# A change to a kernel

A Trainium2 kernel in Tile for eight cores. Each change is traced through the code before it is run; then its result is given, and at the end why.

## The inputs

From the reference program:

~~~python
kernel_name = 'mk_xattn_seq_d1_seqx_r2_4d67ff'
~~~

The reference program's inputs, by name, type and shape, before any split over the cores:

~~~text
x: bfloat16 [8, 224, 512]
ctx_1024: bfloat16 [8, 750, 512]
L0_xattn_Wq: bfloat16 [512, 512]
L0_xattn_bq: bfloat16 [512]
L0_xattn_Wk: bfloat16 [512, 512]
L0_xattn_bk: bfloat16 [512]
L0_xattn_Wv: bfloat16 [512, 512]
L0_xattn_bv: bfloat16 [512]
L0_xattn_Wo: bfloat16 [512, 512]
L0_xattn_bo: bfloat16 [512]
L0_xattn_gamma: bfloat16 [512]
L0_xattn_beta: bfloat16 [512]
~~~

## The kernel

This version passes the check below.

~~~python
import numpy as np
from concourse import mybir
import concourse.bass as bass
from concourse.replica_groups import get_dma_mask_from_physical, logical_to_physical_core_id
from concourse.libnrt import PhysicalAddress
BF = mybir.dt.bfloat16
F32 = mybir.dt.float32
ACT = mybir.ActivationFunctionType
ALU = mybir.AluOpType
B8 = ("core_a", "core_b", "hbm")
def input_shard_spec():
    return {"x": (B8, None, None), "ctx_1024": (B8, None, None)}
def kernel(tc, ins, outs):
    nc = tc.nc
    x, ctx = ins["x"], ins["ctx_1024"]
    out = outs[0]
    Wq, Wk, Wv, Wo = (ins["L0_xattn_W" + n] for n in "qkvo")
    bq, bk, bv, bo = (ins["L0_xattn_b" + n] for n in "qkvo")
    gamma, beta = ins["L0_xattn_gamma"], ins["L0_xattn_beta"]
    H, D, NK, KT = 16, 32, 750, 6
    QO, QN = (0, 128), (128, 96)
    OVER = KT * 128 - NK
    PIECES = ((0, 0, 256), (0, 256, 512), (1, 0, 256), (1, 256, 512))
    ZMAX = 1e18
    MK = 4
    SLOT = 2304
    SCALE = 1.0 / float(np.sqrt(np.float32(D)))
    with (
        tc.tile_pool(name="sb", bufs=1) as sb,
        tc.tile_pool(name="work", bufs=2) as wk,
        tc.tile_pool(name="psS", bufs=3, space=bass.MemoryType.PSUM) as psS,
        tc.tile_pool(name="psP", bufs=2, space=bass.MemoryType.PSUM) as psP,
    ):
        c2 = ctx[:, :, :].rearrange("b s d -> (b s) d")
        x2 = x[:, :, :].rearrange("b s d -> (b s) d")
        cT = sb.tile([128, 4, KT * 128], BF, name="cT")
        xT = sb.tile([128, 4, 224], BF, name="xT")
        WT = {n: sb.tile([128, 4, 512], BF, name="WT" + n) for n in "qkvo"}
        xin = sb.tile([128, 2, 512], BF, name="xin")
        w0 = {n: sb.tile([128, 512], BF, name="w0" + n) for n in "qk"}
        brow = sb.tile([8, 128], BF, name="brow")
        for i, bb in enumerate((bq, bk)):
            nc.gpsimd.dma_start(out=brow[4 * i : 4 * i + 4, :], in_=bb[:].rearrange("(t p) -> t p", p=128))
        nc.sync.dma_start(out=w0["k"][:], in_=Wk[0:128, :])
        nc.scalar.dma_start(out=xin[:, 0, :], in_=x2[0:128, :])
        nc.scalar.dma_start(out=xin[0:96, 1, :], in_=x2[128:224, :])
        nc.sync.dma_start(out=w0["q"][:], in_=Wq[0:128, :])
        for i, lo in enumerate((0, 256, NK - 256)):
            nc.sync.dma_start_transpose(out=cT[:, :, 256 * i : 256 * i + 256], in_=c2[lo : lo + 256, :])
        nc.sync.dma_start_transpose(out=WT["k"][:, :, 128:512], in_=Wk[128:512, :])
        nc.sync.dma_start_transpose(out=WT["q"][:, :, 128:512], in_=Wq[128:512, :])
        nc.sync.dma_start_transpose(out=WT["v"][:], in_=Wv[:, :])
        nc.sync.dma_start(out=xin[96:97, 1, :], in_=bo[:].unsqueeze(0))
        bvb = sb.tile([128, 512], BF, name="bvb")
        gab = sb.tile([128, 512], BF, name="gab")
        beb = sb.tile([128, 512], BF, name="beb")
        nc.sync.dma_start(out=bvb[:], in_=bv[:].partition_broadcast(128))
        nc.sync.dma_start_transpose(out=WT["o"][:], in_=Wo[:, :])
        nc.sync.dma_start(out=gab[:], in_=gamma[:].partition_broadcast(128))
        nc.sync.dma_start(out=beb[:], in_=beta[:].partition_broadcast(128))
        nc.scalar.preload_act_table_set("natural_log_exp_and_others")
        warm = sb.tile([128, 512], BF, name="warm")
        nc.vector.memset(warm[:], 0.0)
        ident = sb.tile([128, 128], BF, name="ident")
        nc.gpsimd.memset(ident[:], 0.0)
        nc.gpsimd.affine_select(
            out=ident[:], in_=ident[:], compare_op=ALU.not_equal, fill=1.0, base=0,
            pattern=[[-1, 128]], channel_multiplier=1,
        )
        idb = sb.tile([97, 96], BF, name="idb")
        nc.gpsimd.tensor_copy(idb[0:96, :], ident[0:96, 0:96])
        nc.gpsimd.memset(idb[96:97, :], 1.0)
        bor = sb.tile([128, 512], BF, name="bor")
        e0 = sb.tile([128, 128], BF, name="e0")
        nc.gpsimd.memset(bor[:], 0.0)
        nc.gpsimd.memset(e0[:], 0.0)
        nc.gpsimd.memset(e0[0:1, :], 1.0)
        nc.gpsimd.dma_start(out=bor[0:1, :], in_=bo[:].unsqueeze(0))
        ones = sb.tile([128, 2, 32], BF, name="ones")
        nc.vector.memset(ones[:], 1.0)
        nc.vector.memset(ones[0:OVER, 1, :], 0.0)
        every = [sb.tile([n, 8, 512], BF, name=f"every{c}") for c, n in enumerate(QN)]
        Va = sb.tile([128, KT, 512], BF, name="Va")
        P = sb.tile([128, 4 * KT, 4, 224], BF, name="P")
        KTt = sb.tile([128, 4, KT * 128], BF, name="KTt")
        QT = sb.tile([128, 4, 224], BF, name="QT")
        bias = sb.tile([128, 8], F32, name="bias")
        epst = sb.tile([128, 1], F32, name="epst")
        nc.vector.memset(epst[:], 1e-5)
        L = sb.tile([128, 4, 224], F32, name="L")
        cs = sb.tile([128, 6], F32, name="cs")
        okc = sb.tile([128, 6], BF, name="okc")
        fl = sb.tile([1, 2], mybir.dt.int32, name="fl")
        OT = sb.tile([128, 4, 224], BF, name="OT")
        wps = psP.tile([128, 512], F32, name="mm")
        for i in range(5):
            nc.tensor.matmul(wps[:], warm[:, 0:128], warm[:], start=True, stop=True)
        def t_x():
            ps = psP.tile([128, 4, 224], BF, name="mm")
            for a in range(2):
                n = QN[a]
                for c in range(4):
                    nc.tensor.transpose(
                        ps[:, c, QO[a] : QO[a] + n], xin[0:n, a, c * 128 : (c + 1) * 128], ident[0:n, 0:n]
                    )
            nc.vector.tensor_copy(xT[:, 0:2, :], ps[:, 0:2, :])
            nc.scalar.copy(xT[:, 2:4, :], ps[:, 2:4, :])
        def t_w0(n):
            ps = psP.tile([128, 4, 128], BF, name="mm")
            for c in range(4):
                nc.tensor.transpose(ps[:, c, :], w0[n][:, c * 128 : (c + 1) * 128], ident[:])
            nc.vector.tensor_copy(WT[n][:, :, 0:128], ps[:])
        def t_bias():
            ps = psP.tile([128, 16], BF, name="mm")
            nc.tensor.transpose(ps[:, 0:8], brow[:], ident[0:8, 0:8])
            nc.vector.tensor_copy(bias[:], ps[:, 0:8])
        def q_proj(m):
            ps = psP.tile([128, 224], F32, name="mm")
            for c in range(4):
                nc.tensor.matmul(
                    ps[:], WT["q"][:, c, m * 128 : (m + 1) * 128], xT[:, c, :], start=(c == 0), stop=(c == 3)
                )
                yield 224
            if m == 0:
                nc.scalar.activation(QT[:, m, :], ps[:], ACT.Identity, bias=bias[:, m : m + 1])
            else:
                nc.vector.tensor_scalar(QT[:, m, :], ps[:], bias[:, m : m + 1], None, ALU.add)
        def k_proj(m, lo, n):
            ps = psP.tile([128, n], F32, name="mm")
            ks = slice(lo, lo + n)
            for c in range(4):
                nc.tensor.matmul(
                    ps[:], WT["k"][:, c, m * 128 : (m + 1) * 128], cT[:, c, ks], start=(c == 0), stop=(c == 3)
                )
                yield n
            nc.vector.tensor_scalar(KTt[:, m, ks], ps[:], bias[:, 4 + m : 5 + m], None, ALU.add)
        def v_proj(kt):
            ps = psP.tile([128, 512], F32, name="mm")
            for c in range(4):
                nc.tensor.matmul(
                    ps[:], cT[:, c, kt * 128 : (kt + 1) * 128], WT["v"][:, c, :], start=(c == 0), stop=(c == 3)
                )
                yield 512
            nc.vector.tensor_tensor(Va[:, kt, :], ps[:], bvb[:], ALU.add)
            if kt == MK:
                nc.gpsimd.memset(Va[0:OVER, kt, :], 0.0)
        def s_unit(lo, hi, o=0, n=224):
            k = hi - lo
            ps = [psS.tile([128, 2, 512], F32, name="S") for _ in range(2)]
            for i in range(lo, hi):
                m, kt = divmod(i, KT)
                for j in range(4):
                    r = slice(32 * j, 32 * j + 32)
                    nc.tensor.matmul(
                        ps[j // 2][:, j % 2, (i - lo) * n : (i - lo + 1) * n],
                        KTt[r, m, kt * 128 : (kt + 1) * 128],
                        QT[r, m, o : o + n],
                        start=True,
                        stop=True,
                    )
            for h in range(2):
                nc.scalar.activation(
                    P[:, lo:hi, 2 * h : 2 * h + 2, o : o + n].rearrange("p i j q -> p j i q"),
                    ps[h][:, :, 0 : k * n].rearrange("p j (i q) -> p j i q", q=n),
                    ACT.Exp,
                    scale=SCALE,
                )
        def pv(m0, ch):
            n, o = QN[ch], QO[ch]
            acc = psP.tile([128, 2, 2, n], F32, name="mm")
            for m in (m0, m0 + 1):
                passes = [(0, kt) for kt in range(KT)] + [(1, None), (1, MK)]
                for i, (z, kt) in enumerate(passes):
                    for j in range(4):
                        h = 4 * m + j
                        p = P[:, m * KT + kt, j, o : o + n] if kt is not None else Zs[m][:, j, o : o + n]
                        nc.tensor.matmul(
                            acc[32 * j : 32 * j + 32, m - m0, z, :],
                            ones[:, int(kt == MK), :] if z else Va[:, kt, 32 * h : 32 * h + 32],
                            p,
                            start=(i == 0),
                            stop=(kt == KT - 1 or i == len(passes) - 1),
                            skip_group_check=True,
                        )
                    yield n
            mm, qs = slice(m0, m0 + 2), slice(o, o + n)
            R = wk.tile([128, 2, 128], F32, name="R")
            nc.scalar.activation(L[:, mm, qs], acc[:, :, 1, :], ACT.Ln)
            nc.scalar.activation(
                R[:, :, 0:n], L[:, mm, qs], ACT.Exp, scale=-1.0, accum_out=cs[:, 3 * ch + m0 // 2 : 3 * ch + m0 // 2 + 1]
            )
            nc.vector.tensor_tensor(OT[:, mm, qs], acc[:, :, 0, :], R[:, :, 0:n], ALU.mult)
        Zs, Zb = [[sb.tile([128, 4, 224], BF, name=f"z{n}{m}") for m in range(4)] for n in "sb"]
        def z_sum(U):
            def add(eng, z, m, a, b, qs):
                p = [P[:, m * KT + t, :, qs] if isinstance(t, int) else t[:, :, qs] for t in (a, b)]
                eng.tensor_tensor(z[:, :, qs], p[0], p[1], ALU.add)
            V, G = nc.vector, nc.gpsimd
            if U < 8:
                for m in range(2):
                    k = U - 3 * m
                    if k == 2:
                        add(V, Zs[m], m, 0, 1, slice(0, 224))
                        add(G, Zb[m], m, 2, 3, slice(0, 224))
                    elif k == 3:
                        add(G, Zb[m], m, Zb[m], 5, slice(0, 224))
                    elif k == 4:
                        add(V, Zs[m], m, Zs[m], Zb[m], slice(0, 224))
            for ch in range(2):
                k, qs = U - 6 - 3 * ch, slice(QO[ch], QO[ch] + QN[ch])
                if k == 1:
                    add(V, Zs[2], 2, 0, 1, qs)
                    add(G, Zb[2], 2, 2, 3, qs)
                elif k == 2:
                    add(G, Zb[3], 3, 0, 1, qs)
                    add(G, Zb[2], 2, Zb[2], 5, qs)
                elif k == 3:
                    add(V, Zs[2], 2, Zs[2], Zb[2], qs)
                    add(V, Zs[3], 3, 2, 3, qs)
                    add(G, Zb[3], 3, Zb[3], 5, qs)
                elif k == 4:
                    add(V, Zs[3], 3, Zs[3], Zb[3], qs)
        zs = {}
        ys = [sb.tile([n, 512], BF, name=f"y{c}") for c, n in enumerate(QN)]
        def out_proj(ch, ms, first=False, last=False):
            n, o = QN[ch], QO[ch]
            if first:
                zs[ch] = psS.tile([128, 2, 512], F32, name="S")
            halves = [(zs[ch][0:n, f, 0:256], slice(256 * f, 256 * f + 256)) for f in range(2)]
            if first:
                for z, c in halves:
                    if ch == 0:
                        nc.tensor.matmul(z, ident[:], xin[:, 0, c], start=True, stop=False)
                        yield 256
                        nc.tensor.matmul(z, e0[:], bor[:, c], start=False, stop=False)
                    else:
                        nc.tensor.matmul(z, idb[:], xin[0:97, 1, c], start=True, stop=False)
                    yield 256
            for z, c in halves:
                for m in ms:
                    nc.tensor.matmul(
                        z, OT[:, m, o : o + n], WT["o"][:, m, c], start=False, stop=(last and m == ms[-1])
                    )
                    yield 256
        def check_sums(ch):
            o, n = QO[ch], QN[ch]
            c = slice(3 * ch, 3 * ch + 3)
            junk = wk.tile([128, 4, 128], BF, name="junk")
            nc.scalar.activation(junk[:, :, 0:n], L[:, :, o : o + n], ACT.Exp, accum_out=cs[:, 3 * ch + 2 : 3 * ch + 3])
            nc.vector.tensor_scalar(okc[:, c], cs[:, c], ZMAX, None, ALU.is_le)
        def flag(ch):
            if ch == 0:
                counts.append(psS.tile([128, 2, 512], F32, name="S"))
            count = counts[0][0:1, ch, 0:1]
            k = 3 * ch + 3
            for i in range(k):
                nc.tensor.matmul(count, ones[:, 0, 0:1], okc[:, i : i + 1], start=(i == 0), stop=(i == k - 1))
            return lambda: nc.vector.tensor_scalar(fl[:, ch : ch + 1], count, 128.0 * k, None, ALU.is_lt)
        counts = []
        def layernorm(ch, between=lambda: None):
            n = QN[ch]
            z = zs[ch][0:n, :, 0:256]
            st = wk.tile([128, 2, 6], F32, name="st")
            mv = wk.tile([128, 2], F32, name="mv")
            rs = wk.tile([128, 1], F32, name="rs")
            t = wk.tile([128, 512], F32, name="t")
            for f in range(2):
                nc.vector.bn_stats(st[0:n, f], z[:, f])
            nc.vector.bn_aggr(mv[0:n], st[0:n])
            between()
            for f in range(2):
                c = slice(256 * f, 256 * f + 256)
                nc.vector.scalar_tensor_tensor(t[0:n, c], z[:, f], mv[0:n, 0:1], gab[0:n, c], ALU.subtract, ALU.mult)
            yield
            nc.scalar.activation(rs[0:n], mv[0:n, 1:2], ACT.Ln, bias=epst[0:n])
            nc.scalar.activation(rs[0:n], rs[0:n], ACT.Exp, scale=-0.5)
            y = ys[ch]
            for _, a, b in (p for p in PIECES if p[0] == ch):
                nc.vector.scalar_tensor_tensor(y[:, a:b], t[0:n, a:b], rs[0:n], beb[0:n, a:b], ALU.mult, ALU.add)
        E = mybir.EngineType
        def run(g):
            for _ in g:
                pass
        def chain(*gs):
            for g in gs:
                yield from g
        def fill(g, budget):
            while budget > 0:
                c = next(g, None)
                if c is None:
                    return
                budget -= c
        with tc.manual_schedule(engines={E.PE, E.Activation, E.DVE, E.Pool}):
            t_w0("k")
            t_x()
            t_w0("q")
            t_bias()
            run(k_proj(0, 0, 256))
            run(q_proj(0))
            order = [k_proj(0, 256, 256), k_proj(0, 512, 256), k_proj(1, 0, 384), k_proj(1, 384, 384), q_proj(1)]
            order += [k_proj(2, 0, 384), k_proj(2, 384, 384), q_proj(2), k_proj(3, 0, 384), q_proj(3)]
            order += [k_proj(3, 384, 384)] + [v_proj(kt) for kt in range(KT)]
            order += [pv(0, 0), pv(2, 0)]
            g = chain(*order)
            units = [(2 * i, 2 * i + 2, 0, 224) for i in range(6)]
            units += [(lo, lo + 4, QO[c], QN[c]) for c in range(2) for lo in (12, 16, 20)]
            for U, unit in enumerate(units):
                s_unit(*unit)
                fill(g, SLOT if U else 2048)
                z_sum(U)
                if U == 8:
                    for e in every:
                        nc.gpsimd.memset(e[:, 0, 0:2], 0.0)
            run(g)
            z_sum(12)
            check_sums(0)
            z_sum(13)
            g = pv(0, 1)
            run(out_proj(0, [], first=True))
            fill(g, 4 * 96)
            run(out_proj(0, [0, 1]))
            fill(g, 4 * 96)
            run(out_proj(0, [2, 3], last=True))
            count = flag(0)
            fill(g, 8 * 96)
            g2 = pv(2, 1)
            fill(g2, 16 * 96)
            norm = layernorm(0, count)
            next(norm)
            run(g)
            run(g2)
            run(norm)
            check_sums(1)
            run(out_proj(1, [0, 1], first=True))
            run(out_proj(1, [2, 3], last=True))
            run(layernorm(1, flag(1)))
        def softmax_with_max():
            for ch in range(2):
                n, o = QN[ch], QO[ch]
                for m in range(4):
                    acc = psP.tile([128, 128], F32, name="mm")
                    for j in range(4):
                        h = 4 * m + j
                        r = slice(32 * j, 32 * j + 32)
                        s = psS.tile([128, 2, 512], F32, name="S")
                        for hf in range(2):
                            nc.tensor.matmul(
                                s[0:n, hf, 0:384], QT[r, m, o : o + n], KTt[r, m, 384 * hf : 384 * hf + 384],
                                start=True, stop=True,
                            )
                        p = wk.tile([128, KT, 128], BF, name="slowp")
                        pt = wk.tile([128, KT, 128], BF, name="slowpt")
                        mx = wk.tile([128, 2], F32, name="slowm")
                        nc.vector.reduce_max(mx[0:n, 0:1], s[0:n, :, 0:384], axis=mybir.AxisListType.XY)
                        nc.vector.tensor_scalar(mx[0:n, 0:1], mx[0:n, 0:1], -SCALE, None, ALU.mult)
                        pf = p[0:n].rearrange("q t k -> q (t k)")
                        nc.scalar.activation(
                            pf.rearrange("q (f k) -> q f k", f=2), s[0:n, :, 0:384], ACT.Exp, bias=mx[0:n, 0:1], scale=SCALE
                        )
                        nc.vector.memset(p[0:n, MK, 0:OVER], 0.0)
                        nc.vector.reduce_sum(mx[0:n, 1:2], pf, axis=mybir.AxisListType.X)
                        nc.vector.reciprocal(mx[0:n, 1:2], mx[0:n, 1:2])
                        nc.vector.tensor_scalar(pf, pf, mx[0:n, 1:2], None, ALU.mult)
                        tp = psS.tile([128, KT, 128], BF, name="S")
                        for kt in range(KT):
                            nc.tensor.transpose(tp[:, kt, 0:n], p[0:n, kt, :], ident[0:n, 0:n])
                        nc.vector.tensor_copy(pt[:, :, 0:n], tp[:, :, 0:n])
                        for kt in range(KT):
                            nc.tensor.matmul(
                                acc[r, 0:n], Va[:, kt, 32 * h : 32 * h + 32], pt[:, kt, 0:n],
                                start=(kt == 0), stop=(kt == KT - 1),
                            )
                    nc.vector.tensor_copy(OT[:, m, o : o + n], acc[:, 0:n])
                run(out_proj(ch, [0, 1, 2, 3], first=True, last=True))
                run(layernorm(ch))
        groups = [list(range(8))]
        with tc.collective(replica_groups=groups, shared_outs=[e[:] for e in every], sems=len(PIECES)) as cc:
            def arms(engines):
                for arm in tc.SwitchCoreId(engines, n=128):
                    base = arm.logical - arm.logical % 8
                    yield arm.logical % 8, [logical_to_physical_core_id(base + r) for r in range(8)]
            def send(i, rank, phys):
                ch, a, b = PIECES[i]
                to = PhysicalAddress.from_phys(phys[0])
                cc.remote_dma(
                    every[ch][:, rank, a:b], ys[ch][:, a:b], remote_sem=cc.sems[i], pid=to.pnc, routing_id=to.rid,
                    dma_engine_mask=get_dma_mask_from_physical(phys[rank], phys[0]),
                )
            def own_rows(eng, ch):
                eng.dma_start(out=out[0, QO[ch] : QO[ch] + QN[ch], :], in_=ys[ch][:])
            def receive(i, phys):
                ch, a, b = PIECES[i]
                total = sum(get_dma_mask_from_physical(p, phys[0]).bit_count() for p in phys[1:])
                cc.wait_inc(cc.sems[i], total, acquire=[every[ch][:, :, a:b]])
                nc.sync.dma_start(
                    out=out[1:8, QO[ch] : QO[ch] + QN[ch], a:b].rearrange("r p f -> p r f"), in_=every[ch][:, 1:8, a:b]
                )
            def load_flag(ch, engines):
                return nc.values_load(fl[0:1, ch : ch + 1], engines=engines, min_val=0, max_val=1)
            slow0 = load_flag(0, (E.Pool,))
            for rank, phys in arms([E.Pool, E.SP, E.Activation]):
                if rank == 0:
                    own_rows(nc.sync, 0)
                    own_rows(nc.scalar, 1)
                    cc.wait_entry_barrier(synchronizes=[e[:] for e in every])
                    for i in range(len(PIECES)):
                        receive(i, phys)
                else:
                    with tc.If(slow0 == 0):
                        cc.rebase()
                        send(0, rank, phys)
                        send(1, rank, phys)
                        with tc.If(load_flag(1, (E.Pool,)) == 0):
                            send(2, rank, phys)
                            send(3, rank, phys)
            slow = load_flag(1, (E.PE, E.Activation, E.DVE, E.Pool, E.SP))
            with tc.If(slow != 0):
                softmax_with_max()
            for rank, phys in arms([E.Pool, E.SP, E.Activation]):
                with tc.If(slow != 0):
                    if rank == 0:
                        own_rows(nc.scalar, 0)
                        own_rows(nc.scalar, 1)
                    else:
                        cc.rebase()
                        send(2, rank, phys)
                        send(3, rank, phys)
                        with tc.If(slow0 != 0):
                            send(0, rank, phys)
                            send(1, rank, phys)
~~~

## The check

Each version is built for the chip and then run in the instruction-level simulator with its race detector on. The run must end, and the outputs must be finite and agree with the reference within bounds. A version can fail by a data race, a semaphore race, a deadlock, NaN or inf, wrong values, a read of memory that it has not written, or a refusal by the build. The simulator fills memory that was never written with NaN and refuses most reads of bytes that still belong to an earlier tile. Tile gives a tile its slot at its first write; tiles of one tag take their slots in the order in which the code first writes them, while other ready work may be reordered; a deadlock over slots is found when the kernel is built.

## Change 1, to the kernel above

~~~diff
--- before.py
+++ after.py
@@ -80,6 +80,7 @@
         nc.vector.memset(ones[:], 1.0)
         nc.vector.memset(ones[0:OVER, 1, :], 0.0)
         every = [sb.tile([n, 8, 512], BF, name=f"every{c}") for c, n in enumerate(QN)]
+        redone = [sb.tile([n, 8, 512], BF, name=f"redone{c}") for c, n in enumerate(QN)]
         Va = sb.tile([128, KT, 512], BF, name="Va")
         P = sb.tile([128, 4 * KT, 4, 224], BF, name="P")
         KTt = sb.tile([128, 4, KT * 128], BF, name="KTt")
@@ -90,7 +91,9 @@
         L = sb.tile([128, 4, 224], F32, name="L")
         cs = sb.tile([128, 6], F32, name="cs")
         okc = sb.tile([128, 6], BF, name="okc")
-        fl = sb.tile([1, 2], mybir.dt.int32, name="fl")
+        fl = sb.tile([16, 1], mybir.dt.int32, name="fl")
+        flags = sb.tile([16, 8, 1], mybir.dt.int32, name="flags")
+        anyf = sb.tile([1, 8], mybir.dt.int32, name="anyf")
         OT = sb.tile([128, 4, 224], BF, name="OT")
         wps = psP.tile([128, 512], F32, name="mm")
         for i in range(5):
@@ -189,6 +192,7 @@
             nc.scalar.activation(
                 R[:, :, 0:n], L[:, mm, qs], ACT.Exp, scale=-1.0, accum_out=cs[:, 3 * ch + m0 // 2 : 3 * ch + m0 // 2 + 1]
             )
+            yield 0
             nc.vector.tensor_tensor(OT[:, mm, qs], acc[:, :, 0, :], R[:, :, 0:n], ALU.mult)
         Zs, Zb = [[sb.tile([128, 4, 224], BF, name=f"z{n}{m}") for m in range(4)] for n in "sb"]
         def z_sum(U):
@@ -248,15 +252,11 @@
             junk = wk.tile([128, 4, 128], BF, name="junk")
             nc.scalar.activation(junk[:, :, 0:n], L[:, :, o : o + n], ACT.Exp, accum_out=cs[:, 3 * ch + 2 : 3 * ch + 3])
             nc.vector.tensor_scalar(okc[:, c], cs[:, c], ZMAX, None, ALU.is_le)
-        def flag(ch):
-            if ch == 0:
-                counts.append(psS.tile([128, 2, 512], F32, name="S"))
-            count = counts[0][0:1, ch, 0:1]
-            k = 3 * ch + 3
-            for i in range(k):
-                nc.tensor.matmul(count, ones[:, 0, 0:1], okc[:, i : i + 1], start=(i == 0), stop=(i == k - 1))
-            return lambda: nc.vector.tensor_scalar(fl[:, ch : ch + 1], count, 128.0 * k, None, ALU.is_lt)
-        counts = []
+        def flag():
+            count = psS.tile([128, 2, 512], F32, name="S")[0:16, 0, 0:1]
+            for i in range(6):
+                nc.tensor.matmul(count, ones[:, 0, 0:16], okc[:, i : i + 1], start=(i == 0), stop=(i == 5))
+            return lambda: nc.vector.tensor_scalar(fl[:], count, 128.0 * 6, None, ALU.is_lt)
         def layernorm(ch, between=lambda: None):
             n = QN[ch]
             z = zs[ch][0:n, :, 0:256]
@@ -309,6 +309,7 @@
                 fill(g, SLOT if U else 2048)
                 z_sum(U)
                 if U == 8:
+                    nc.gpsimd.memset(flags[:], 0)
                     for e in every:
                         nc.gpsimd.memset(e[:, 0, 0:2], 0.0)
             run(g)
@@ -321,19 +322,20 @@
             run(out_proj(0, [0, 1]))
             fill(g, 4 * 96)
             run(out_proj(0, [2, 3], last=True))
-            count = flag(0)
             fill(g, 8 * 96)
             g2 = pv(2, 1)
             fill(g2, 16 * 96)
-            norm = layernorm(0, count)
+            norm = layernorm(0)
             next(norm)
+            next(g)
+            run(norm)
+            next(g2)
             run(g)
             run(g2)
-            run(norm)
             check_sums(1)
             run(out_proj(1, [0, 1], first=True))
             run(out_proj(1, [2, 3], last=True))
-            run(layernorm(1, flag(1)))
+            run(layernorm(1, flag()))
         def softmax_with_max():
             for ch in range(2):
                 n, o = QN[ch], QO[ch]
@@ -374,57 +376,71 @@
                 run(out_proj(ch, [0, 1, 2, 3], first=True, last=True))
                 run(layernorm(ch))
         groups = [list(range(8))]
-        with tc.collective(replica_groups=groups, shared_outs=[e[:] for e in every], sems=len(PIECES)) as cc:
+        NP = len(PIECES)
+        with tc.collective(
+            replica_groups=groups, shared_outs=[e[:] for e in every + redone] + [flags[:]], sems=NP + 8
+        ) as cc:
+            FLAGS, REDONE = cc.sems[NP], [None, *cc.sems[NP + 1 :]]
             def arms(engines):
                 for arm in tc.SwitchCoreId(engines, n=128):
                     base = arm.logical - arm.logical % 8
                     yield arm.logical % 8, [logical_to_physical_core_id(base + r) for r in range(8)]
-            def send(i, rank, phys):
-                ch, a, b = PIECES[i]
+            def mask(rank, phys):
+                return get_dma_mask_from_physical(phys[rank], phys[0])
+            def send(dst, src, sem, rank, phys):
                 to = PhysicalAddress.from_phys(phys[0])
                 cc.remote_dma(
-                    every[ch][:, rank, a:b], ys[ch][:, a:b], remote_sem=cc.sems[i], pid=to.pnc, routing_id=to.rid,
-                    dma_engine_mask=get_dma_mask_from_physical(phys[rank], phys[0]),
-                )
+                    dst, src, remote_sem=sem, pid=to.pnc, routing_id=to.rid, dma_engine_mask=mask(rank, phys)
+                )
+            def send_piece(i, rank, phys):
+                ch, a, b = PIECES[i]
+                send(every[ch][:, rank, a:b], ys[ch][:, a:b], cc.sems[i], rank, phys)
             def own_rows(eng, ch):
                 eng.dma_start(out=out[0, QO[ch] : QO[ch] + QN[ch], :], in_=ys[ch][:])
-            def receive(i, phys):
+            def receive(sem, into, phys):
+                cc.wait_inc(sem, sum(mask(r, phys).bit_count() for r in range(1, 8)), acquire=[into])
+            def receive_piece(i, phys):
                 ch, a, b = PIECES[i]
-                total = sum(get_dma_mask_from_physical(p, phys[0]).bit_count() for p in phys[1:])
-                cc.wait_inc(cc.sems[i], total, acquire=[every[ch][:, :, a:b]])
+                receive(cc.sems[i], every[ch][:, :, a:b], phys)
                 nc.sync.dma_start(
                     out=out[1:8, QO[ch] : QO[ch] + QN[ch], a:b].rearrange("r p f -> p r f"), in_=every[ch][:, 1:8, a:b]
                 )
-            def load_flag(ch, engines):
-                return nc.values_load(fl[0:1, ch : ch + 1], engines=engines, min_val=0, max_val=1)
-            slow0 = load_flag(0, (E.Pool,))
+            def load(v, engines):
+                return nc.values_load(v, engines=engines, min_val=0, max_val=1)
             for rank, phys in arms([E.Pool, E.SP, E.Activation]):
                 if rank == 0:
                     own_rows(nc.sync, 0)
                     own_rows(nc.scalar, 1)
-                    cc.wait_entry_barrier(synchronizes=[e[:] for e in every])
-                    for i in range(len(PIECES)):
-                        receive(i, phys)
+                    cc.wait_entry_barrier(synchronizes=[e[:] for e in every + redone] + [flags[:]])
+                    receive_piece(0, phys)
+                    receive_piece(1, phys)
+                    receive(FLAGS, flags[:], phys)
+                    receive_piece(2, phys)
+                    receive_piece(3, phys)
+                    for k in (4, 2, 1):
+                        src = anyf if k < 4 else flags[0:1, :, 0]
+                        nc.gpsimd.tensor_tensor(anyf[:, 0:k], src[:, 0:k], src[:, k : 2 * k], ALU.max)
+                    with tc.If(load(anyf[0:1, 0:1], (E.Pool, E.SP)) != 0):
+                        for r in range(1, 8):
+                            with tc.If(load(flags[0:1, r, 0:1], (E.Pool, E.SP)) != 0):
+                                cc.wait_inc(
+                                    REDONE[r], 2 * mask(r, phys).bit_count(), acquire=[e[:, r] for e in redone]
+                                )
+                                for ch in range(2):
+                                    nc.sync.dma_start(
+                                        out=out[r, QO[ch] : QO[ch] + QN[ch], :], in_=redone[ch][:, r, :]
+                                    )
                 else:
-                    with tc.If(slow0 == 0):
-                        cc.rebase()
-                        send(0, rank, phys)
-                        send(1, rank, phys)
-                        with tc.If(load_flag(1, (E.Pool,)) == 0):
-                            send(2, rank, phys)
-                            send(3, rank, phys)
-            slow = load_flag(1, (E.PE, E.Activation, E.DVE, E.Pool, E.SP))
-            with tc.If(slow != 0):
+                    send_piece(0, rank, phys)
+                    send_piece(1, rank, phys)
+                    send(flags[:, rank], fl[:], FLAGS, rank, phys)
+                    send_piece(2, rank, phys)
+                    send_piece(3, rank, phys)
+            with tc.If(load(fl[0:1, 0:1], (E.PE, E.Activation, E.DVE, E.Pool, E.SP)) != 0):
                 softmax_with_max()
-            for rank, phys in arms([E.Pool, E.SP, E.Activation]):
-                with tc.If(slow != 0):
-                    if rank == 0:
-                        own_rows(nc.scalar, 0)
-                        own_rows(nc.scalar, 1)
-                    else:
-                        cc.rebase()
-                        send(2, rank, phys)
-                        send(3, rank, phys)
-                        with tc.If(slow0 != 0):
-                            send(0, rank, phys)
-                            send(1, rank, phys)
+                for rank, phys in arms([E.Pool, E.SP, E.Activation]):
+                    for ch in range(2):
+                        if rank == 0:
+                            own_rows(nc.scalar, ch)
+                        else:
+                            send(redone[ch][:, rank], ys[ch][:], REDONE[rank], rank, phys)
~~~

### Trace

1. The hunks in order.
   - Two SBUF tiles `redone0`/`redone1` `[n, 8, 512]` bf16 are added.
   - `fl` becomes `[16, 1]`; `flags [16, 8, 1]` and `anyf [1, 8]`, both int32, are added.
   - `pv` gains `yield 0` between the `R` activation and the `OT` multiply.
   - `flag()` becomes one six-matmul count over 16 output partitions, in a `psS` tile of tag `S`.
   - `flags` gets a memset at `U == 8`.
   - The tail of the manual schedule is reordered.
   - The collective gets 12 semaphores and five shared outputs. Pieces are sent unconditionally, a flag is sent, and the repair goes to `redone`; the `cc.rebase()` calls go.

2. SBUF space. The `redone` tiles add 2 * 8 * 512 * 2 = 16384 bytes per partition. The large old tiles are `P` 43008, `WT` 16384, `every` 16384, the eight `z` tiles 14336, and `cT`, `Va`, `KTt` at 6144 each. With the rest, `sb` is about 130000 bytes and `work` about 14500. The new sum is near 161000, well below the roughly 208 KiB that the Trainium skill page on SBUF gives as usable.

3. Does `yield 0` upset `fill`? `pv(0, 1)` yields 16 times 96. The fills of 4 * 96, 4 * 96 and 8 * 96 take exactly 16 and stop after the last matmul. `next(g)` then issues `Ln` and `Exp` and stops at `yield 0`. `g2` is filled by 16 * 96 likewise, and `next(g2)` issues its two activations. `run(g)` and `run(g2)` issue the multiplies. In the chunk-0 chain a zero leaves the budget positive and `fill` continues; `run(g)` after the units finishes anything left. No multiply is dropped.

4. Slots during the reordering. The two `acc` tiles hold the two `mm` slots, and no other `mm` tile is created until both multiplies are issued. The two `R` tiles fill the two `work` slots. Engine order on ScalarE is g's Ln/Exp, norm's Ln/Exp, g2's Ln/Exp; on VectorE it is norm's first half, norm's `y`, then the two `OT` products. Each waits only on work already issued. `out_proj(1, ...)` follows on TensorE and reads `OT` after both products. No cycle closes.

5. PSUM tag `S`. There are three slots of two banks. `zs[0]` is taken first, then `zs[1]`, then `count`. `zs[0]` was last read in `next(norm)`. The old code also had `zs[0]`, a count tile and `zs[1]`. The first count matmul follows `out_proj(1)`, when the unit tiles are long read, so the third slot is free.

6. Are the count's operands right? `ones[:, 0, 0:16]` is stationary `[128, 16]`, all ones, because the zeroed strip is index 1. `okc[:, i : i + 1]` is `[128, 1]`, so the output is `[16, 1]`, matching `[0:16, 0, 0:1]`. The six matmuls start at i = 0 and stop at 5. Columns 0..2 come from `check_sums(0)` and 3..5 from `check_sums(1)`; `cs` columns 0, 1, 2 and 3, 4, 5 are written by `accum_out`. A normal input gives 768, and 768 < 768 yields 0 on all 16 partitions. VectorE may read PSUM and write the int32 SBUF tile.

7. Semaphores. `NP` is 4, so `FLAGS` is semaphore 4 and `cc.sems[5:]` gives seven entries after `None`: `REDONE[1]` to `REDONE[7]`. Each piece semaphore takes one send from each of ranks 1..7, and the wait is the sum of the seven mask counts. `FLAGS` takes one send per rank, with the same sum. `REDONE[r]` has one sender and two sends, and the wait is `2 * mask(r, phys).bit_count()`. Each has one full-total wait, so no partial total releases a reader.

8. Does the flag transfer fit? `flags[:, rank]` is `[16, 1]` and the source `fl[:]` is `[16, 1]`.

9. Rank 0's reduction. `flags` is zeroed on Pool before the entry barrier, whose `synchronizes` list names it. After `receive(FLAGS, flags[:], phys)` column 0 is 0 and 1..7 hold remote values. For k = 4, `flags[0:1, :, 0]` split at 4 writes `anyf[:, 0:4]`; k = 2 reads `0:2` and `2:4`; k = 1 reads 0 and 1. Every `anyf` byte read was written, and the operands are SBUF, legal for GpSimd. All run on partition 0, one Q7 core, and Tile orders the dependencies. With all flags 0 the nested `If` is skipped.

10. Who writes `redone`? No local memset exists, while `every` gets `memset(e[:, 0, 0:2], 0.0)`. Tile gives a slot at the first write, so does something touch `redone` unslotted? In code order it is named in `shared_outs`, then in the entry barrier, then `wait_inc(..., acquire=[e[:, r] for e in redone])` precedes its output DMA. The remote sends into it stand later still. Whether an acquire, or being a shared output, counts as a first write lies in unprinted collective code. At run time no byte of it is read when the flags are 0, and its tags are its own, so no earlier tile owns its bytes.

11. The removed `cc.rebase()`. Old sends under an `If` inside an arm had it once per outer `If`, and the deeper `If` around pieces 2 and 3 had none. Now the first five sends are unconditional in the arm, and the remaining two sit in arms opened within an outer `If`. What rebase does is not printed, and the Trainium skill does not say. Nothing printed makes the new placement illegal.

12. Repair hazards. `softmax_with_max` rewrites `ys` while early sends may read it, and repaired rows overwrite `out` rows. Both are local accesses under Tile's tracking, and both sit under a flag that is 0 for ordinary inputs. With step 6's zero flag neither runs.

13. Weighing. The counts, shapes, slots and schedule close. The riskiest new access is the unwritten `redone` as a shared output; the `acquire` of `redone` before its output DMA closes it as far as the printed lines show, with a builder refusal the main alternative. The forecast is a pass, held with moderate confidence.

Verdict before the run: it passes the check (chance of passing: 57 in 100).

### Result

The version was refused by the build.

~~~text
AssertionError: tensor_tensor on nc.gpsimd: max on dt.int32 tiles is rejected by neuron-cc (NCC_EBIR039 "Integer operation max with dtype int32 not supported on Pool engine"): the neuron-cc build used here keeps 32-bit integer compares, max and min on the Vector engine by policy (the compiler back end's canOpExecuteOnPool), not for want of a Pool datapath; use nc.vector.tensor_tensor, and revisit this check if neuron-cc changes that policy
~~~

## Trying a fix

The message refuses an int32 `max` issued as `tensor_tensor` on `nc.gpsimd`. Change 1 adds that call in rank 0's arm: `flags` and `anyf` are both int32 tiles, and the loop over k = 4, 2, 1 combines them with `ALU.max` on Pool. Step 9 checked memory and data order, but the operation and dtype also decide. It is the only printed Pool call of that kind. A repair has to supply a value that is nonzero exactly when some flag is nonzero. Moving the call to `nc.vector`, as the message offers, would use an engine that `arms([E.Pool, E.SP, E.Activation])` does not name. The Trainium skill page on the GPSIMD engine gives an exact add there when all operands share one 32-bit integer dtype. With column 0 zero and seven flags of 0 or 1, the sum lies in 0..7, so the bound of 1 in `load` must be 7 for this read.

~~~diff
--- before.py
+++ after.py
@@ -406,6 +406,6 @@
                     out=out[1:8, QO[ch] : QO[ch] + QN[ch], a:b].rearrange("r p f -> p r f"), in_=every[ch][:, 1:8, a:b]
                 )
-            def load(v, engines):
-                return nc.values_load(v, engines=engines, min_val=0, max_val=1)
+            def load(v, engines, top=1):
+                return nc.values_load(v, engines=engines, min_val=0, max_val=top)
             for rank, phys in arms([E.Pool, E.SP, E.Activation]):
                 if rank == 0:
@@ -420,6 +420,6 @@
                     for k in (4, 2, 1):
                         src = anyf if k < 4 else flags[0:1, :, 0]
-                        nc.gpsimd.tensor_tensor(anyf[:, 0:k], src[:, 0:k], src[:, k : 2 * k], ALU.max)
-                    with tc.If(load(anyf[0:1, 0:1], (E.Pool, E.SP)) != 0):
+                        nc.gpsimd.tensor_tensor(anyf[:, 0:k], src[:, 0:k], src[:, k : 2 * k], ALU.add)
+                    with tc.If(load(anyf[0:1, 0:1], (E.Pool, E.SP), 7) != 0):
                         for r in range(1, 8):
                             with tc.If(load(flags[0:1, r, 0:1], (E.Pool, E.SP)) != 0):
~~~

The int32 add is legal on Pool, and a sum of flags that are never negative is zero only when all are zero, so the branch is decided as before. No tile, count or wait changes. The refusal stopped the build early, so later faults may have been hidden: `redone` has no local write, unlike `every`, and the repair sends lost `cc.rebase()`. These keep the forecast moderate. Chance of passing: 62 in 100.

The patched version passed the check.

The pass confirms that the build accepts the int32 add and that the check found nothing else, `redone` and the sends without `cc.rebase()` included; the patched version was not run on a chip. Where all flags are 0, as steps 6 and 12 expect for ordinary inputs, the repair branches are built but skipped, so the pass does not show that the repair itself is right. The patch cures the fault for the check and gives up no overlap and no part of the change. Issuing the max on VectorE, with `E.DVE` added to the arms, would be another place to mend, untested.

## Why change 1 failed

The rule is the build's own: the compiler's policy keeps 32-bit integer compares, max and min off Pool. The assertion looks at operation, dtype and engine, so no flag value or order of events matters. Before the change nothing was reduced on Pool in int32: the flag was loaded straight from `fl`, and the `tensor_tensor` calls on Pool were bf16 adds.

On a chip. The build refuses this version, so no program exists and nothing reaches a chip.

The trace in hindsight. Step 9 is false where it says "the operands are SBUF, legal for GpSimd". It checked the memory and the partition, and never asked whether Pool accepts the operation on that dtype. The diff prints all three facts: `nc.gpsimd`, `ALU.max`, and `mybir.dt.int32` on both tiles. A reader needed the build's own rule, but this was the one new arithmetic form on Pool.

Step 13 then named the unwritten `redone` as the riskiest access; the patched version keeps `redone` and passes. Its statement that the `acquire` closes that access goes further than step 10, which left it open.

Step 5 stands.

To carry over. When a change adds an instruction on `nc.gpsimd`, check the operation, dtype and engine as well as memory and partitions: 32-bit integer compares, max and min issued as `tensor_tensor` are refused there by the build, while the int32 add, with one dtype throughout, was accepted.
